# A change to a kernel

A Trainium2 kernel in raw Bass. Each change is traced through the code before it is run; then its result is given, and at the end why.

## The inputs

From the reference program:

~~~python
kernel_name = 'mk_conv_seq_d2_conv_nhwc384_r4_8acd6d'
~~~

The reference program's inputs, by name, type and shape:

~~~text
x: float32 [16, 16, 16, 96]
L0_conv_n1_g: float32 [96]
L0_conv_n1_b: float32 [96]
L0_conv_w_in: float32 [96, 192]
L0_conv_b_in: float32 [192]
L0_conv_k_conv: float32 [3, 3, 1, 192]
L0_conv_on_g: float32 [192]
L0_conv_on_b: float32 [192]
L0_conv_w_out: float32 [192, 96]
L0_conv_b_out: float32 [96]
L0_conv_n2_g: float32 [96]
L0_conv_n2_b: float32 [96]
L0_conv_w1: float32 [96, 384]
L0_conv_b1: float32 [384]
L0_conv_w2: float32 [384, 96]
L0_conv_b2: float32 [96]
L1_conv_norm1_scale: float32 [96]
L1_conv_norm1_bias: float32 [96]
L1_conv_Wu: float32 [96, 96]
L1_conv_bu: float32 [96]
L1_conv_Wg: float32 [96, 96]
L1_conv_bg: float32 [96]
L1_conv_A: float32 [96, 96]
L1_conv_norm2_scale: float32 [96]
L1_conv_norm2_bias: float32 [96]
L1_conv_mlp_w1: float32 [96, 384]
L1_conv_mlp_b1: float32 [384]
L1_conv_mlp_w2: float32 [384, 96]
L1_conv_mlp_b2: float32 [96]
~~~

## The kernel

This version passes the check below. Parts that the changes do not touch are left out, as marked.

~~~python
from contextlib import ExitStack
import concourse.bass as bass
from concourse import mybir
F32 = mybir.dt.float32
F32R = mybir.dt.float32r
ALU = mybir.AluOpType
ACT = mybir.ActivationFunctionType
IMAGES, SIDE, D = 16, 16, 96
INNER, HIDDEN, STEPS = 2 * D, 4 * D, 8
DECAY, GAIN = 0.6, 0.4
P = 128
TOKENS = SIDE * SIDE
TILES = IMAGES // 2
TILE = 2 * TOKENS
CHUNKS = TILE // P
HB = INNER - P
HJ = HIDDEN // P
ROW = SIDE + 1
IMG = ROW * ROW
LEAD = ROW + 1
TAPS = [(dy, dx) for dy in (-1, 0, 1) for dx in (-1, 0, 1)]
EPS0, EPS1 = 1e-5, 1e-6
COLS = (["n1_g", "n1_b", "b_inA", "b_inB"] + [f"kA{t}" for t in range(9)] + [f"kB{t}" for t in range(9)]
# ... lines 24 to 27 left out
def tile_known(t):
    return not isinstance(t, int) or 0 <= t < TILES
def wait(engine, sem, count):
    if not isinstance(count, int) or count > 0:
        engine.wait_ge(sem, count)
def build(nc, x, cols_d, rows_d, w0_d, w1_d, mix_d, ident_d, out):
    x_d = x.rearrange("(t i p) f -> t p i f", i=2, p=P)
    out_d = out.rearrange("(t i p) f -> t p i f", i=2, p=P)
    with ExitStack() as ctx:
        def sb(name, cols, dt=F32, rows=P):
            return ctx.enter_context(nc.sbuf_tensor(name, [rows, cols], dt))
        def sem(name):
            return ctx.enter_context(nc.semaphore(name))
        bank = [ctx.enter_context(nc.psum_tensor(f"bank{b}", [P, 512], F32)) for b in range(8)]
        cols = sb("cols", len(COLS))
        rows = sb("rows", 3 * D)
        w0 = sb("w0", 1248)
        w1 = sb("w1", 960)
        mix = sb("mix", 2 * TOKENS)
        ident = sb("ident", P)
# ... lines 48 to 54 left out
        a_i, a_half, wuT = sb("a_i", D), sb("a_half", D), sb("wuT", D)
        bias = sb("bias", 16)
        brow = sb("brow", D)
        B = {n: bias[:, k:k + 1] for k, n in enumerate(
            ["inA", "inB", "b1_0", "b1_1", "b1_2", "m1_0", "m1_1", "m1_2", "u", "u_neg_half", "g_half", "v_half"])}
        def col(name, n=P):
            k = COLS.index(name)
            return cols[0:n, k:k + 1]
        x_all = sb("x_all", TILES * CHUNKS * D)
        st1, mv1, rs1, ng1 = sb("st1", 24), sb("mv1", 8), sb("rs1", 4), sb("ng1", 4)
        st2, mv2, rs2, ng2 = sb("st2", 24), sb("mv2", 8), sb("rs2", 4), sb("ng2", 4)
        stm, mvm, rsm = sb("stm", 24), sb("mvm", 8), sb("rsm", 4)
        st3, mv3, rs3 = sb("st3", 24), sb("mv3", 8), sb("rs3", 4)
        st4, mv4, rs4, ng4 = sb("st4", 24), sb("mv4", 8), sb("rs4", 4), sb("ng4", 4)
        power, minus, eps0, eps1 = (sb(n, 4) for n in ("power", "minus", "eps0", "eps1"))
        xn1, xn2, xn3, xn4 = (sb(f"xn{k}", CHUNKS * D) for k in (1, 2, 3, 4))
        xc1, xc2, xc3, xc4 = (sb(f"xc{k}", TILE) for k in (1, 2, 3, 4))
        xh1, xh2, xh3, xh4 = (sb(f"xh{k}", TILE, F32R) for k in (1, 2, 3, 4))
        xl1, xl2, xl3, xl4 = (sb(f"xl{k}", TILE, F32R) for k in (1, 2, 3, 4))
        SPAN_A, SPAN_B = LEAD + 2 * IMG + LEAD, LEAD + IMG + LEAD
        pA, pB = sb("pA", SPAN_A), sb("pB", SPAN_B)
        cA, cB = sb("cA", (2 * SIDE + 1) * SIDE), sb("cB", TOKENS)
        local = sb("local", 2 * 2 * INNER)
        mixed = sb("mixed", 2 * 2 * INNER)
        mcA, mcB = sb("mcA", TILE), sb("mcB", TOKENS)
        xb, x2, x2b = sb("xb", CHUNKS * D), sb("x2", CHUNKS * D), sb("x2b", CHUNKS * D)
        hid = sb("hid", HJ * TILE)
        th, nu, vh, q, h8 = (sb(n, TILE) for n in ("th", "nu", "vh", "q", "h8"))
        x4, x4b, y = sb("x4", CHUNKS * D), sb("x4b", CHUNKS * D), sb("y", CHUNKS * D)
        hid1 = sb("hid1", HJ * TILE)
        s = {n: sem(n) for n in (
            "w0_loaded", "w1_loaded", "ones_set", "pads_zero", "prep", "prep_psum",
            "x_loaded", "bn1_step", "mv1_ready", "ln1_step", "xn1_ready", "trx_done", "x1_split", "x1_lo",
            "p_psum", "p_ready", "conv_step", "ltr_done", "local_ready", "mix_done", "mixed_ready",
            "bnm_step", "mvm_ready", "lnm_step", "mtr_done", "mc_ready", "wout_done", "xb_ready", "x2_ready",
            "bn2_step", "mv2_ready", "ln2_step", "xn2_ready", "x2b_ready", "tr2_done", "x2_split", "x2_lo",
            "hid_psum", "gelu_done", "w2_done", "x3_ready",
            "bn3_step", "mv3_ready", "ln3_step", "xn3_ready", "tr3_done", "x3_split", "x3_lo", "ugv_psum",
            "ugv_ready", "bits_set", "seeded", "step_done", "q_ready", "h8_ready", "trh_done", "x4_ready",
            "bn4_step", "mv4_ready", "ln4_step", "xn4_ready", "x4b_ready", "tr4_done", "x4_split", "x4_lo",
            "hid1_psum", "gelu1_done", "m2_done", "y_ready", "y_stored")}
        block = ctx.enter_context(nc.Block())
        def x_tile(t):
            return x_all[:, bass.ts(t, CHUNKS * D)]
        def half(h):
            return slice(h * TOKENS, (h + 1) * TOKENS)
        def rec(k, h):
            return bank[2 * h + k % 2][0:D, 0:TOKENS]
        def run(engine, body, first, steady, after, last):
            for i in range(first, steady):
                body(i)
            with engine.Fori(steady, after) as i:
                body(i)
            for i in range(after, last):
                body(i)
        def run0(engine, body):
            run(engine, body, -2, 2, TILES - 2, TILES + 2)
        def run1(engine, body):
            run(engine, body, -2, 2, TILES - 2, TILES + 2)
        @block.sync
        def _(sp):
            sp.dma_start(x_tile(0).rearrange("p (i f) -> p i f", i=2), x_d[0]).then_inc(s["x_loaded"], 16)
            sp.dma_start(cols[:, :], cols_d).then_inc(s["w0_loaded"], 16)
            sp.dma_start(ident[:, :], ident_d).then_inc(s["w0_loaded"], 16)
            sp.dma_start(w0[:, :], w0_d).then_inc(s["w0_loaded"], 16)
            sp.dma_start(rows[:, :], rows_d.broadcast_to([P, 3 * D])).then_inc(s["w0_loaded"], 16)
            sp.dma_start(mix[:, :].rearrange("p (k n) -> p k n", k=2),
                         mix_d.rearrange("(k p) n -> p k n", p=P)).then_inc(s["w0_loaded"], 16)
            sp.dma_start(w1[:, :], w1_d).then_inc(s["w1_loaded"], 16)
            for t in range(1, TILES):
                sp.wait_ge(s["x_loaded"], 16 * t)
                sp.dma_start(x_tile(t).rearrange("p (i f) -> p i f", i=2), x_d[t]).then_inc(s["x_loaded"], 16)
            with sp.Fori(0, TILES) as t:
                sp.wait_ge(s["y_ready"], t + 1)
                sp.dma_start(out_d[bass.ds(t, 1)].rearrange("t p i f -> (t p) i f"),
                             y[:, :].rearrange("p (i f) -> p i f", i=2)).then_inc(s["y_stored"], 16)
            sp.wait_ge(s["y_stored"], 16 * TILES)
        @block.gpsimd
        def _(pool):
            pool.memset(ones[:, :], 1.0).then_inc(s["ones_set"], 1)
            for constant, value in ((power, -0.5), (minus, -1.0), (eps0, EPS0), (eps1, EPS1)):
                pool.memset(constant[:, :], value).then_inc(s["ones_set"], 1)
            for zeroed in (pA, pB, woB0, woB1):
                pool.memset(zeroed[:, :], 0.0).then_inc(s["pads_zero"], 1)
            pool.wait_ge(s["ones_set"], 5)
            def split_low(lo, v, hi):
                return pool.tensor_tensor(lo[0:D, :], v[0:D, :], hi[0:D, :].bitcast(F32), ALU.subtract)
            def inverse_std(rs, mv, eps, step, done):
                pool.tensor_tensor(rs[:, :], mv[:, 1:8:2], eps[:, :], ALU.add).then_inc(step, 1)
                pool.wait_ge(step, done + 1)
                pool.tensor_tensor(rs[:, :], rs[:, :], power[:, :], ALU.pow).then_inc(step, 1)
            def minus_mean(ng, mv, step):
                pool.tensor_tensor(ng[:, :], mv[:, 0:8:2], minus[:, :], ALU.mult).then_inc(step, 1)
            def normalize(xn, v, ng, rs, ready):
                for k in range(CHUNKS):
                    pool.tensor_scalar(xn[:, k * D:(k + 1) * D], v[:, k * D:(k + 1) * D], ng[:, k:k + 1],
                                       rs[:, k:k + 1], ALU.add, ALU.mult).then_inc(ready, 1)
            def add_row(res, v, row, ready):
                pool.tensor_tensor(res[:, :].rearrange("p (k c) -> p k c", c=D),
                                   v.rearrange("p (k c) -> p k c", c=D),
                                   row.unsqueeze(1).broadcast_to([P, CHUNKS, D]), ALU.add).then_inc(ready, 1)
            def body0(i):
                n, f, m, g = i + 2, i + 1, i - 1, i - 2
                if tile_known(n):
                    pool.wait_ge(s["mv1_ready"], 4 * n + 4)
                    wait(pool, s["xn1_ready"], 4 * n)
                    minus_mean(ng1, mv1, s["ln1_step"])
                    inverse_std(rs1, mv1, eps0, s["ln1_step"], 4 * n + 1)
                    pool.wait_ge(s["ln1_step"], 4 * n + 3)
                    pool.tensor_tensor(ng1[:, :], ng1[:, :], rs1[:, :], ALU.mult).then_inc(s["ln1_step"], 1)
                if tile_known(f):
                    pool.wait_ge(s["x1_split"], 2 * f + 2)
                    wait(pool, s["p_psum"], 2 * f)
                    split_low(xl1, xc1, xh1).then_inc(s["x1_lo"], 1)
                if tile_known(m):
                    pool.wait_ge(s["x_loaded"], 16 * m + 16)
                    if isinstance(i, int) and i == 1:
                        pool.wait_ge(s["prep"], PREP_BROW)
                    wait(pool, s["x2_ready"], 4 * m)
                    add_row(xb, x_tile(m), brow[:, :], s["xb_ready"])
                if tile_known(g):
                    pool.wait_ge(s["x2_split"], 2 * g + 2)
                    wait(pool, s["hid_psum"], 3 * g)
                    split_low(xl2, xc2, xh2).then_inc(s["x2_lo"], 1)
                if tile_known(m):
                    pool.wait_ge(s["mvm_ready"], 4 * m + 4)
                    inverse_std(rsm, mvm, eps0, s["lnm_step"], 2 * m)
                    pool.wait_ge(s["mv2_ready"], 4 * m + 4)
                    minus_mean(ng2, mv2, s["ln2_step"])
                    inverse_std(rs2, mv2, eps0, s["ln2_step"], 3 * m + 1)
                    wait(pool, s["x3_ready"], m)
                    pool.wait_ge(s["ln2_step"], 3 * m + 3)
                    wait(pool, s["tr2_done"], m)
                    add_row(x2b, x2[:, :], rows[:, D:2 * D], s["x2b_ready"])
                    normalize(xn2, x2, ng2, rs2, s["xn2_ready"])
            run0(pool, body0)
            def body1(i):
                n, f, m = i + 2, i + 1, i - 1
                if tile_known(m):
                    pool.wait_ge(s["mv4_ready"], 4 * m + 4)
                    wait(pool, s["xn4_ready"], 4 * m)
                    inverse_std(rs4, mv4, eps1, s["ln4_step"], 2 * m)
                if tile_known(n):
                    pool.wait_ge(s["mv3_ready"], 4 * n + 4)
                    wait(pool, s["xn3_ready"], 4 * n)
                    inverse_std(rs3, mv3, eps1, s["ln3_step"], 2 * n)
                if tile_known(f):
                    pool.wait_ge(s["x3_split"], 2 * f + 2)
                    wait(pool, s["ugv_psum"], 3 * f)
                    split_low(xl3, xc3, xh3).then_inc(s["x3_lo"], 1)
                if tile_known(m):
                    wait(pool, s["y_ready"], m)
                    add_row(x4b, x4[:, :], rows[:, 2 * D:3 * D], s["x4b_ready"])
                    pool.wait_ge(s["x4_split"], 2 * m + 2)
                    wait(pool, s["hid1_psum"], 3 * m)
                    split_low(xl4, xc4, xh4).then_inc(s["x4_lo"], 1)
            run1(pool, body1)
        @block.scalar
        def _(act):
            def split_high(xc, xh, src, done):
                act.activation(xc, src, ACT.Copy).then_inc(done, 1)
                act.activation(xh, src, ACT.Copy).then_inc(done, 1)
            def body0(i):
                n, f, m, g = i + 2, i + 1, i - 1, i - 2
                if tile_known(m):
                    for k in range(2):
                        act.wait_ge(s["ltr_done"], 2 * m + k + 1)
                        if k == 0:
                            wait(act, s["mix_done"], 2 * m)
                        act.activation(local[:, k * 384:(k + 1) * 384], bank[4 + k][:, 0:384],
                                       ACT.Copy).then_inc(s["local_ready"], 1)
                if tile_known(f):
                    act.wait_ge(s["trx_done"], f + 1)
                    wait(act, s["x1_lo"], f)
                    wait(act, s["p_psum"], 2 * f)
                    split_high(xc1[0:D, :].rearrange("c (i p a) -> c i a p", i=2, a=2),
                               xh1[0:D, :].rearrange("c (i p a) -> c i a p", i=2, a=2),
                               bank[0][0:D, :].rearrange("c (i a p) -> c i a p", i=2, a=2), s["x1_split"])
                if tile_known(n):
                    act.wait_ge(s["ln1_step"], 4 * n + 4)
                    act.wait_ge(s["x_loaded"], 16 * n + 16)
                    wait(act, s["trx_done"], n)
                    xt = x_tile(n)
                    for k in range(CHUNKS):
                        act.activation(xn1[:, k * D:(k + 1) * D], xt[:, k * D:(k + 1) * D], ACT.Identity,
                                       bias=ng1[:, k:k + 1], scale=rs1[:, k:k + 1]).then_inc(s["xn1_ready"], 1)
                if tile_known(m):
                    wait(act, s["mtr_done"], m)
                    wait(act, s["mvm_ready"], 4 * m)
                    for a in range(2):
                        act.wait_ge(s["mix_done"], 2 * m + a + 1)
                        act.activation(mixed[:, a * 384:(a + 1) * 384], bank[4 + a][:, 0:384],
                                       ACT.Copy).then_inc(s["mixed_ready"], 1)
                if tile_known(g):
                    act.wait_ge(s["tr2_done"], g + 1)
                    wait(act, s["x2_lo"], g)
                    wait(act, s["hid_psum"], 3 * g)
                    split_high(xc2[0:D, :], xh2[0:D, :], bank[1][0:D, :], s["x2_split"])
                if tile_known(m):
                    act.wait_ge(s["mtr_done"], m + 1)
                    wait(act, s["wout_done"], m)
                    act.activation(mcA[:, :], bank[4][:, :], ACT.Copy).then_inc(s["mc_ready"], 1)
                    act.activation(mcB[:, :], bank[5][:, 0:TOKENS], ACT.Copy).then_inc(s["mc_ready"], 1)
                if tile_known(g):
                    wait(act, s["w2_done"], g)
                    for j in range(HJ):
                        act.wait_ge(s["hid_psum"], 3 * g + j + 1)
                        act.activation(hid[:, j * TILE:(j + 1) * TILE], bank[6 + j % 2][:, :], ACT.Gelu,
                                       bias=B[f"b1_{j}"]).then_inc(s["gelu_done"], 1)
                if tile_known(f):
                    act.wait_ge(s["p_psum"], 2 * f + 2)
                    if isinstance(i, int) and i == -1:
                        act.wait_ge(s["pads_zero"], 4)
                        act.wait_ge(s["prep"], PREP_BIAS0)
                    wait(act, s["conv_step"], 18 * f)
                    inA = pA[:, LEAD:LEAD + 2 * IMG].rearrange("c (i r w) -> c i r w", i=2, w=ROW)
                    act.activation(inA[:, :, 0:SIDE, 0:SIDE],
                                   bank[2][:, :].rearrange("c (i r w) -> c i r w", i=2, w=SIDE),
                                   ACT.Identity, bias=B["inA"]).then_inc(s["p_ready"], 1)
                    inB = pB[:, LEAD:LEAD + IMG].rearrange("c (r w) -> c r w", w=ROW)
                    act.activation(inB[:, 0:SIDE, 0:SIDE],
                                   bank[3][:, 0:TOKENS].rearrange("c (r w) -> c r w", w=SIDE),
                                   ACT.Identity, bias=B["inB"]).then_inc(s["p_ready"], 1)
            act.preload_act_table(ACT.Gelu)
            run0(act, body0)
            def body1(i):
                f, c, m, g = i + 1, i, i - 1, i - 2
                def seed(k):
                    if tile_known(c):
                        for h in range(2):
                            if k != 1:
                                wait(act, s["q_ready"], QS * c + (2 * k - 2 + h if k else h - 1))
                            act.activation(rec(k, h), vh[0:D, half(h)], ACT.Copy).then_inc(s["seeded"], 1)
                def gelu(j):
                    if tile_known(g):
                        if j == 0:
                            wait(act, s["m2_done"], g)
                        act.wait_ge(s["hid1_psum"], 3 * g + j + 1)
                        act.activation(hid1[:, j * TILE:(j + 1) * TILE], bank[M1_BANK[j]][:, :],
                                       ACT.Gelu_apprx_tanh, bias=B[f"m1_{j}"]).then_inc(s["gelu1_done"], 1)
                if tile_known(c):
                    if isinstance(i, int) and i == 0:
                        act.wait_ge(s["bits_set"], 4)
                    act.wait_ge(s["ugv_psum"], 3 * c + 1)
                    wait(act, s["seeded"], 14 * c)
                    act.activation(vh[0:D, :], bank[V_BANK][0:D, :], ACT.Identity,
                                   bias=B["v_half"][0:D]).then_inc(s["ugv_ready"], 1)
                    act.wait_ge(s["ugv_psum"], 3 * c + 2)
                    wait(act, s["q_ready"], QS * c)
                    act.activation(th[0:D, :], bank[G_BANK][0:D, :], ACT.Tanh, bias=B["g_half"][0:D],
                                   scale=0.5).then_inc(s["ugv_ready"], 1)
                    act.wait_ge(s["ugv_ready"], 3 * c + 1)
                seed(0)
                if tile_known(c):
                    act.wait_ge(s["ugv_psum"], 3 * c + 3)
                    wait(act, s["h8_ready"], c)
                    act.activation(nu[0:D, :], bank[U_BANK][0:D, :], ACT.Identity, bias=B["u_neg_half"][0:D],
                                   scale=-0.5).then_inc(s["ugv_ready"], 1)
                seed(1)
                gelu(0)
                gelu(1)
                seed(2)
                gelu(2)
                seed(3)
                if tile_known(f):
                    act.wait_ge(s["tr3_done"], f + 1)
                    wait(act, s["x3_lo"], f)
                    wait(act, s["ugv_psum"], 3 * f)
                    split_high(xc3[0:D, :], xh3[0:D, :], bank[4][0:D, :], s["x3_split"])
                seed(4)
                seed(5)
                if tile_known(m):
                    act.wait_ge(s["tr4_done"], m + 1)
                    wait(act, s["x4_lo"], m)
                    wait(act, s["hid1_psum"], 3 * m)
                    split_high(xc4[0:D, :], xh4[0:D, :], bank[4][0:D, :], s["x4_split"])
                seed(6)
# ... lines 332 to 334 left out
        def _(dve):
            def stats(st, mv, chunk, step, ready, t, between=lambda: None):
                for k in range(CHUNKS):
                    dve.bn_stats(st[:, 6 * k:6 * k + 6], chunk(k)).then_inc(step, 1)
                dve.wait_ge(step, 4 * t + 4)
                between()
                for k in range(CHUNKS):
                    dve.bn_aggr(mv[:, 2 * k:2 * k + 2], st[:, 6 * k:6 * k + 6]).then_inc(ready, 1)
            count = [0]
            def prep(instruction):
                count[0] += 1
                instruction.then_inc(s["prep"], 1)
                return count[0]
            def split_weight(v, hi, lo, width, done):
                dve.wait_ge(s["prep"], done)
                high = prep(dve.tensor_copy(hi[0:D, 0:width], v[0:D, 0:width]))
                dve.wait_ge(s["prep"], high)
                return prep(dve.tensor_tensor(lo[0:D, 0:width], v[0:D, 0:width],
                                              hi[0:D, 0:width].bitcast(F32), ALU.subtract))
            def w0s(name, n=P):
                return w0[0:n, W0[name][0]:W0[name][1]]
            def w1s(name, n=P):
                return w1[0:n, W1[name][0]:W1[name][1]]
            def scaled(res, v, factor, scale2=None):
                return prep(dve.tensor_scalar(res, v, factor, scale2, ALU.mult, ALU.bypass if scale2 is None else ALU.mult))
            def setup0():
# ... lines 361 to 371 left out
                for k, name in enumerate(("inA", "inB", "b1_0", "b1_1", "b1_2")):
                    done = prep(dve.tensor_tensor(B[name], bank[0][:, k:k + 1],
                                                  col({"inA": "b_inA", "inB": "b_inB"}.get(name, name)), ALU.add))
                assert done == PREP_BIAS0
                dve.wait_ge(s["prep_psum"], 2)
                done = prep(dve.tensor_tensor(brow[:, :], bank[1][:, 0:D], rows[:, 0:D], ALU.add))
                assert done == PREP_BROW
                dve.wait_ge(s["prep_psum"], 3)
                dve.wait_ge(s["pads_zero"], 4)
                for res, v, lo, hi in ((woA, woA_f, 0, P), (woB0, woB_f, 0, HB), (woB1, woB_f, HB, P)):
                    done = prep(dve.scalar_tensor_tensor(out=res[lo:hi, :], in0=bank[2][lo:hi, 0:D],
                                                         scalar=-1.0 / INNER, in1=v[lo:hi, :],
                                                         op0=ALU.mult, op1=ALU.add))
                assert done == PREP_WOC
                done = scaled(w1_f[0:D, :], w0s("w1", D), col("n2_g", D))
                done = split_weight(w1_f, w1_h, w1_l, 384, done)
                assert done == PREP_W1
            def setup1():
# ... lines 390 to 395 left out
                dve.wait_ge(s["prep_psum"], 5)
                bu = prep(dve.tensor_tensor(B["u"][0:D], bank[6][0:D, 0:1], col("bu", D), ALU.add))
                assert bu == PREP_BU
                bg = prep(dve.tensor_tensor(B["g_half"][0:D], bank[6][0:D, 1:2], col("bg", D), ALU.add))
                for j in range(HJ):
                    prep(dve.tensor_tensor(B[f"m1_{j}"], bank[6][:, 2 + j:3 + j], col(f"m1_{j}"), ALU.add))
                dve.wait_ge(s["prep"], bg)
                scaled(B["u_neg_half"][0:D], B["u"][0:D], -0.5)
                scaled(B["g_half"][0:D], B["g_half"][0:D], 0.5)
                scaled(w3_f[0:D, 0:2 * D], w1[0:D, 0:2 * D], col("s3", D))
                dve.wait_ge(s["prep_psum"], 6)
                done = scaled(w3_f[0:D, 2 * D:3 * D], bank[5][0:D, 0:D], col("s3", D), 0.5)
                split_weight(w3_f, w3_h, w3_l, 3 * D, done)
                dve.wait_ge(s["prep_psum"], 7)
                scaled(B["v_half"][0:D], bank[7][0:D, 0:1], 0.5)
                done = scaled(m1_f[0:D, :], w1s("m1", D), col("s4", D))
                done = split_weight(m1_f, m1_h, m1_l, 384, done)
                assert done == PREP_ALL
            def body0(i):
                n, c, m, g = i + 2, i, i - 1, i - 2
                def tap(k):
                    if not tile_known(c):
                        return
                    dy, dx = TAPS[k]
                    at = LEAD + dy * ROW + dx
                    srcA = pA[:, at:at + (2 * SIDE + 1) * ROW].rearrange("c (r w) -> c r w", w=ROW)[:, :, 0:SIDE]
                    srcB = pB[:, at:at + SIDE * ROW].rearrange("c (r w) -> c r w", w=ROW)[:, :, 0:SIDE]
                    for grp, (acc, src, kc) in enumerate(((cA, srcA, col(f"kA{k}")), (cB, srcB, col(f"kB{k}")))):
                        acc = acc[:, :].rearrange("c (r w) -> c r w", w=SIDE)
                        if k == 0:
                            dve.wait_ge(s["p_ready"], 2 * c + 1 + grp)
                            dve.tensor_scalar(acc, src, kc, None, ALU.mult).then_inc(s["conv_step"], 1)
                        else:
                            dve.wait_ge(s["conv_step"], 18 * c + 2 * k - 1 + grp)
                            dve.scalar_tensor_tensor(out=acc, in0=src, scalar=kc, in1=acc,
                                                     op0=ALU.mult, op1=ALU.add).then_inc(s["conv_step"], 1)
                if tile_known(c):
                    wait(dve, s["ltr_done"], 2 * c)
                if tile_known(n):
                    dve.wait_ge(s["x_loaded"], 16 * n + 16)
                    wait(dve, s["ln1_step"], 4 * n)
                    xt = x_tile(n)
                    stats(st1, mv1, lambda k: xt[:, k * D:(k + 1) * D], s["bn1_step"], s["mv1_ready"], n,
                          between=lambda: tap(0))
                else:
                    tap(0)
                for k in range(1, 4):
                    tap(k)
                if tile_known(m):
                    dve.wait_ge(s["mixed_ready"], 2 * m + 2)
                    wait(dve, s["lnm_step"], 2 * m)
                    stats(stm, mvm, lambda k: mixed[:, (k % 2) * 384 + (k // 2) * INNER:(k % 2) * 384 + (k // 2 + 1) * INNER],
                          s["bnm_step"], s["mvm_ready"], m, between=lambda: tap(4))
                else:
                    tap(4)
                for k in range(5, 7):
                    tap(k)
                tap(7)
                if tile_known(m):
                    dve.wait_ge(s["xb_ready"], m + 1)
                    dve.wait_ge(s["lnm_step"], 2 * m + 2)
                    wait(dve, s["xn2_ready"], 4 * m)
                    wait(dve, s["x2b_ready"], m)
                    dve.wait_ge(s["wout_done"], m + 1)
                    for k in range(CHUNKS):
                        dve.scalar_tensor_tensor(out=x2[:, k * D:(k + 1) * D], in0=bank[1][:, k * D:(k + 1) * D],
                                                 scalar=rsm[:, k:k + 1], in1=xb[:, k * D:(k + 1) * D],
                                                 op0=ALU.mult, op1=ALU.add).then_inc(s["x2_ready"], 1)
                    wait(dve, s["ln2_step"], 3 * m)
                    dve.wait_ge(s["x2_ready"], 4 * m + 4)
                    stats(st2, mv2, lambda k: x2[:, k * D:(k + 1) * D], s["bn2_step"], s["mv2_ready"], m,
                          between=lambda: tap(8))
                else:
                    tap(8)
                if tile_known(g):
                    dve.wait_ge(s["x2b_ready"], g + 1)
                    dve.wait_ge(s["w2_done"], g + 1)
                    dve.tensor_tensor(x_tile(g), bank[0][:, 0:384], x2b[:, :], ALU.add).then_inc(s["x3_ready"], 1)
            body0(-2)
            setup0()
# ... lines 476 to 478 left out
            def body1(i):
                n, c, m, g = i + 2, i, i - 1, i - 2
                def step(k):
                    if tile_known(c):
                        for h in range(2):
                            dve.wait_ge(s["step_done"], 14 * c + 2 * k + h + 1)
                            dve.scalar_tensor_tensor(out=q[0:D, half(h)], in0=th[0:D, half(h)], scalar=1.0,
                                                     in1=rec(k, h), op0=ALU.add, op1=ALU.mult)\
                               .then_inc(s["q_ready"], 1)
                def normalize(xn, v, mv, rs, ready):
                    for k in range(CHUNKS):
                        dve.tensor_scalar(xn[:, k * D:(k + 1) * D], v[:, k * D:(k + 1) * D],
                                          mv[:, 2 * k:2 * k + 1], rs[:, k:k + 1],
                                          ALU.subtract, ALU.mult).then_inc(ready, 1)
                if tile_known(c):
                    dve.wait_ge(s["ugv_ready"], 3 * c + 3)
                    dve.scalar_tensor_tensor(out=q[0:D, :], in0=th[0:D, :], scalar=1.0, in1=nu[0:D, :],
                                             op0=ALU.add, op1=ALU.mult).then_inc(s["q_ready"], 1)
                if tile_known(m):
                    dve.wait_ge(s["trh_done"], m + 1)
                    wait(dve, s["xn4_ready"], 4 * m)
                    wait(dve, s["x4b_ready"], m)
                    dve.tensor_tensor(x4[:, :], bank[4][:, 0:384], x_tile(m), ALU.add).then_inc(s["x4_ready"], 1)
                    wait(dve, s["ln4_step"], 2 * m)
                    dve.wait_ge(s["x4_ready"], m + 1)
# ... lines 504 to 523 left out
                if tile_known(g):
                    dve.wait_ge(s["x4b_ready"], g + 1)
                    wait(dve, s["y_stored"], 16 * g)
                    dve.wait_ge(s["m2_done"], g + 1)
                    dve.tensor_tensor(y[:, :], bank[V_BANK][:, 0:384], x4b[:, :], ALU.add).then_inc(s["y_ready"], 1)
                step(5)
                if tile_known(n):
# ... lines 531 to 534 left out
                if tile_known(c):
                    wait(dve, s["trh_done"], c)
                    dve.wait_ge(s["q_ready"], QS * c + QS)
                    dve.scalar_tensor_tensor(out=h8[0:D, :], in0=nu[0:D, :], scalar=-2.0, in1=q[0:D, :],
                                             op0=ALU.mult, op1=ALU.add).then_inc(s["h8_ready"], 1)
            run1(dve, body1)
        @block.tensor
        def _(pe):
            def wc0(name, lo=0, hi=None, n=P):
                a, b = W0[name]
                return w0[0:n, a + lo:b if hi is None else a + hi]
            def wc1(name, lo=0, hi=None, n=P):
                a, b = W1[name]
                return w1[0:n, a + lo:b if hi is None else a + hi]
# ... lines 549 to 564 left out
            def setup1():
                pe.wait_ge(s["w1_loaded"], 16)
                pe.transpose(bank[4][0:D, 0:D], wc1("Wu", n=D), ident[0:D, 0:D]).then_inc(s["prep_psum"], 1)
                pe.matmul(bank[6][0:D, 0:1], wc1("Wu", n=D), col("c3", D), start=True, stop=True)
                pe.matmul(bank[6][0:D, 1:2], wc1("Wg", n=D), col("c3", D), start=True, stop=True)
                for j in range(HJ):
                    last = pe.matmul(bank[6][:, 2 + j:3 + j], wc1("m1", j * P, (j + 1) * P, D), col("c4", D),
                                     start=True, stop=True)
                last.then_inc(s["prep_psum"], 1)
# ... lines 574 to 576 left out
                pe.matmul(bank[7][0:D, 0:1], a_i[0:D, :], B["u"][0:D], start=True, stop=True).then_inc(s["prep_psum"], 1)
            def transposes(dst, src, done):
                for k in range(CHUNKS):
                    last = pe.transpose(dst[0:D, k * P:(k + 1) * P], src[:, k * D:(k + 1) * D], ident[:, :])
                last.then_inc(done, 1)
            def three_passes(dst, wh, wl, xh, xl, first=True, last=True):
                pe.matmul(dst, wh, xh, start=first, stop=False)
                pe.matmul(dst, wh, xl, start=False, stop=False)
                return pe.matmul(dst, wl, xh, start=False, stop=last)
            def body0(i):
                f, m, g = i + 1, i - 1, i - 2
                if isinstance(i, int) and i == 1:
                    pe.wait_ge(s["prep"], PREP_ALL)
                def w1(j):
                    if tile_known(g):
                        if j == 0:
                            pe.wait_ge(s["x2_lo"], g + 1)
                            pe.wait_ge(s["x2_split"], 2 * g + 2)
                        wait(pe, s["gelu_done"], 3 * g + max(j - 1, 0))
                        w = slice(P * j, P * (j + 1))
                        three_passes(bank[6 + j % 2][:, :], w1_h[0:D, w], w1_l[0:D, w], xh2[0:D, :], xl2[0:D, :])\
                            .then_inc(s["hid_psum"], 1)
                if tile_known(m):
                    pe.wait_ge(s["conv_step"], 18 * m + 18)
                    wait(pe, s["mc_ready"], 2 * m)
                    for k in range(2):
                        for part, src in enumerate((cA[:, k * P:(k + 1) * P], cB[:, k * P:(k + 1) * P],
                                                    cA[:, 272 + k * P:272 + (k + 1) * P])):
                            last = pe.transpose(bank[4 + k][:, part * P:(part + 1) * P], src, ident[:, :])
                        last.then_inc(s["ltr_done"], 1)
                if tile_known(f):
                    pe.wait_ge(s["xn1_ready"], 4 * f + 4)
                    wait(pe, s["x3_ready"], f - 3)
                    if isinstance(i, int) and i == -1:
                        pe.wait_ge(s["prep"], PREP_BIAS0)
                    transposes(bank[0], xn1, s["trx_done"])
                if tile_known(m):
                    pe.wait_ge(s["local_ready"], 2 * m + 2)
                    for a in range(2):
                        for k in range(2):
                            last = pe.matmul(bank[4 + a][:, 0:384],
                                             mix[:, k * TOKENS + a * P:k * TOKENS + (a + 1) * P],
                                             local[:, k * 384:(k + 1) * 384], start=(k == 0), stop=(k == 1))
                        last.then_inc(s["mix_done"], 1)
                if tile_known(g):
                    pe.wait_ge(s["xn2_ready"], 4 * g + 4)
                    pe.wait_ge(s["x2_ready"], 4 * g + 4)
                    transposes(bank[1], xn2, s["tr2_done"])
                if tile_known(f):
                    pe.wait_ge(s["x1_lo"], f + 1)
                    pe.wait_ge(s["x1_split"], 2 * f + 2)
                    if isinstance(i, int) and i == -1:
                        pe.wait_ge(s["prep"], PREP_WOC)
                    wait(pe, s["p_ready"], 2 * f)
                    three_passes(bank[2][:, :], wi_h[0:D, 0:P], wi_l[0:D, 0:P], xh1[0:D, :], xl1[0:D, :])\
                        .then_inc(s["p_psum"], 1)
                    for im in range(2):
                        w = slice(P * (im + 1), P * (im + 2))
                        x_ = slice(TOKENS * im, TOKENS * (im + 1))
                        last = three_passes(bank[3][:, 0:TOKENS], wi_h[0:D, w], wi_l[0:D, w], xh1[0:D, x_],
                                            xl1[0:D, x_], first=(im == 0), last=(im == 1))
                    last.then_inc(s["p_psum"], 1)
                if tile_known(m):
                    pe.wait_ge(s["mixed_ready"], 2 * m + 2)
                    for im in range(2):
                        for a in range(2):
                            src = mixed[:, a * 384 + 2 * P * im:a * 384 + 2 * P * im + P]
                            k = 2 * im + a
                            pe.transpose(bank[4][:, k * P:(k + 1) * P], src, ident[:, :])
                    for a in range(2):
                        last = pe.transpose(bank[5][:, a * P:(a + 1) * P], mixed[:, a * 384 + P:a * 384 + 2 * P],
                                            ident[:, :])
                    last.then_inc(s["mtr_done"], 1)
                w1(0)
                if tile_known(m):
                    pe.wait_ge(s["mc_ready"], 2 * m + 2)
                    wait(pe, s["x2_split"], 2 * m)
                    for k in range(CHUNKS):
                        im, a = k // 2, k % 2
                        pe.matmul(bank[1][:, k * D:(k + 1) * D], mcA[:, k * P:(k + 1) * P], woA[:, :],
                                  start=True, stop=False)
                        last = pe.matmul(bank[1][:, k * D:(k + 1) * D], mcB[:, a * P:(a + 1) * P],
                                         (woB0, woB1)[im][:, :], start=False, stop=True)
                    last.then_inc(s["wout_done"], 1)
                w1(1)
                w1(2)
                if tile_known(g):
                    if tile_known(f):
                        pe.wait_ge(s["x1_split"], 2 * f + 2)
                    for j in range(HJ):
                        pe.wait_ge(s["gelu_done"], 3 * g + j + 1)
                        for k in range(CHUNKS):
                            last = pe.matmul(bank[0][:, k * D:(k + 1) * D],
                                             hid[:, j * TILE + k * P:j * TILE + (k + 1) * P],
                                             wc0("w2", j * D, (j + 1) * D), start=(j == 0 and k == 0),
                                             stop=(j == HJ - 1), skip_group_check=True)
                    last.then_inc(s["w2_done"], 1)
# ... lines 674 to 678 left out
            pe.wait_ge(s["x3_ready"], TILES)
            pe.wait_ge(s["p_ready"], 2 * TILES)
            for k in range(2):
                for h in range(2):
                    pe.matmul(rec(k, h), a_half[0:D, :], xc1[0:D, half(h)], start=True, stop=True)\
                      .then_inc(s["bits_set"], 1)
            def body1(i):
                f, c, m, g = i + 1, i, i - 1, i - 2
                def step(k):
                    if tile_known(c):
                        for h in range(2):
                            pe.wait_ge(s["seeded"], 14 * c + 2 * k + h + 1)
                            pe.wait_ge(s["q_ready"], QS * c + max(2 * k + h, 1))
                            pe.matmul(rec(k, h), a_half[0:D, :], q[0:D, half(h)], start=False, stop=True,
                                      skip_group_check=True).then_inc(s["step_done"], 1)
                def ugv(k):
                    if tile_known(f):
                        if k == 0:
                            pe.wait_ge(s["x3_lo"], f + 1)
                            pe.wait_ge(s["x3_split"], 2 * f + 2)
                            wait(pe, s["y_ready"], f - 2)
                        w = slice((2, 1, 0)[k] * D, ((2, 1, 0)[k] + 1) * D)
                        three_passes(bank[(V_BANK, G_BANK, U_BANK)[k]][0:D, :], w3_h[0:D, w], w3_l[0:D, w],
                                     xh3[0:D, :], xl3[0:D, :]).then_inc(s["ugv_psum"], 1)
                def m1(j):
                    if tile_known(g):
                        if j == 0:
                            pe.wait_ge(s["x4_lo"], g + 1)
                            pe.wait_ge(s["x4_split"], 2 * g + 2)
                        if tile_known(c):
                            pe.wait_ge(s["ugv_ready"], 3 * c + j + 1)
                        elif j == 0:
                            pe.wait_ge(s["y_ready"], g)
                        w = slice(P * j, P * (j + 1))
                        three_passes(bank[M1_BANK[j]][:, :], m1_h[0:D, w], m1_l[0:D, w], xh4[0:D, :], xl4[0:D, :])\
                            .then_inc(s["hid1_psum"], 1)
                def m2(j):
                    if tile_known(g):
                        pe.wait_ge(s["gelu1_done"], 3 * g + j + 1)
                        for k in range(CHUNKS):
                            last = pe.matmul(bank[V_BANK][:, k * D:(k + 1) * D],
                                             hid1[:, j * TILE + k * P:j * TILE + (k + 1) * P],
                                             wc1("m2", j * D, (j + 1) * D), start=(j == 0 and k == 0),
                                             stop=(j == HJ - 1), skip_group_check=True)
                        if j == HJ - 1:
                            last.then_inc(s["m2_done"], 1)
# ... lines 725 to 758 left out
QS = 2 * STEPS - 1
V_BANK, G_BANK, U_BANK = M1_BANK = 7, 5, 6
PREP_WOUT = 4
PREP_WIN = 7
PREP_BIAS0 = 12
PREP_BROW = 13
PREP_WOC = 16
PREP_W1 = 19
PREP_WUT = 22
PREP_BU = 23
PREP_ALL = 37
VECTORS = {
# ... lines 771 to 773 left out
def kernel(**inputs):
# ... lines 775 to 779 left out
    def put(name, v):
        cols[:len(v), COLS.index(name)] = v
    def put_inner(name, v):
        k = {"k": lambda g: name.replace("?", g)}["k"]
        put(k("A"), v[:P])
        put(k("B"), np.concatenate([v[P:], v[P:]]))
# ... lines 786 to 805 left out
    w1 = np.zeros((P, 960), np.float32)
# ... lines 807 to 811 left out
    at = np.arange(SIDE)
# ... lines 813 to 819 left out
    args = [nc.dram_tensor(f"in_{n}", v.shape, F32, kind="ExternalInput").ap() for n, v in arrays.items()]
    out = nc.dram_tensor("out", (IMAGES * P, 2 * D), F32, kind="ExternalOutput").ap()
# ... lines 822 to 825 left out
~~~

## The check

Each version is built for the chip and then run in the instruction-level simulator with its race detector on. The run must end, and the outputs must be finite and agree with the reference within bounds. A version can fail by a data race, a semaphore race, a deadlock, NaN or inf, wrong values, a read of memory that it has not written, or a refusal by the build. The simulator fills memory that was never written with NaN and refuses most reads of bytes that still belong to an earlier tile.

## Change 1, to the kernel above

~~~diff
--- before.py
+++ after.py
@@ -111,6 +111,13 @@
             run(engine, body, -2, 2, TILES - 2, TILES + 2)
         def run1(engine, body):
             run(engine, body, -2, 2, TILES - 2, TILES + 2)
+        def tap_views(k):
+            dy, dx = TAPS[k]
+            at = LEAD + dy * ROW + dx
+            shifted = (pA[:, at:at + (2 * SIDE + 1) * ROW], pB[:, at:at + SIDE * ROW])
+            return [(acc[:, :].rearrange("c (r w) -> c r w", w=SIDE),
+                     src.rearrange("c (r w) -> c r w", w=ROW)[:, :, 0:SIDE])
+                    for acc, src in zip((cA, cB), shifted)]
         @block.sync
         def _(sp):
             sp.dma_start(x_tile(0).rearrange("p (i f) -> p i f", i=2), x_d[0]).then_inc(s["x_loaded"], 16)
@@ -155,6 +162,10 @@
                                    row.unsqueeze(1).broadcast_to([P, CHUNKS, D]), ALU.add).then_inc(ready, 1)
             def body0(i):
                 n, f, m, g = i + 2, i + 1, i - 1, i - 2
+                if tile_known(f):
+                    pool.wait_ge(s["x1_split"], 2 * f + 2)
+                    wait(pool, s["p_psum"], 2 * f)
+                    split_low(xl1, xc1, xh1).then_inc(s["x1_lo"], 1)
                 if tile_known(n):
                     pool.wait_ge(s["mv1_ready"], 4 * n + 4)
                     wait(pool, s["xn1_ready"], 4 * n)
@@ -162,10 +173,6 @@
                     inverse_std(rs1, mv1, eps0, s["ln1_step"], 4 * n + 1)
                     pool.wait_ge(s["ln1_step"], 4 * n + 3)
                     pool.tensor_tensor(ng1[:, :], ng1[:, :], rs1[:, :], ALU.mult).then_inc(s["ln1_step"], 1)
-                if tile_known(f):
-                    pool.wait_ge(s["x1_split"], 2 * f + 2)
-                    wait(pool, s["p_psum"], 2 * f)
-                    split_low(xl1, xc1, xh1).then_inc(s["x1_lo"], 1)
                 if tile_known(m):
                     pool.wait_ge(s["x_loaded"], 16 * m + 16)
                     if isinstance(i, int) and i == 1:
@@ -230,14 +237,6 @@
                     split_high(xc1[0:D, :].rearrange("c (i p a) -> c i a p", i=2, a=2),
                                xh1[0:D, :].rearrange("c (i p a) -> c i a p", i=2, a=2),
                                bank[0][0:D, :].rearrange("c (i a p) -> c i a p", i=2, a=2), s["x1_split"])
-                if tile_known(n):
-                    act.wait_ge(s["ln1_step"], 4 * n + 4)
-                    act.wait_ge(s["x_loaded"], 16 * n + 16)
-                    wait(act, s["trx_done"], n)
-                    xt = x_tile(n)
-                    for k in range(CHUNKS):
-                        act.activation(xn1[:, k * D:(k + 1) * D], xt[:, k * D:(k + 1) * D], ACT.Identity,
-                                       bias=ng1[:, k:k + 1], scale=rs1[:, k:k + 1]).then_inc(s["xn1_ready"], 1)
                 if tile_known(m):
                     wait(act, s["mtr_done"], m)
                     wait(act, s["mvm_ready"], 4 * m)
@@ -255,6 +254,14 @@
                     wait(act, s["wout_done"], m)
                     act.activation(mcA[:, :], bank[4][:, :], ACT.Copy).then_inc(s["mc_ready"], 1)
                     act.activation(mcB[:, :], bank[5][:, 0:TOKENS], ACT.Copy).then_inc(s["mc_ready"], 1)
+                if tile_known(n):
+                    act.wait_ge(s["ln1_step"], 4 * n + 4)
+                    act.wait_ge(s["x_loaded"], 16 * n + 16)
+                    wait(act, s["trx_done"], n)
+                    xt = x_tile(n)
+                    for k in range(CHUNKS):
+                        act.activation(xn1[:, k * D:(k + 1) * D], xt[:, k * D:(k + 1) * D], ACT.Identity,
+                                       bias=ng1[:, k:k + 1], scale=rs1[:, k:k + 1]).then_inc(s["xn1_ready"], 1)
                 if tile_known(g):
                     wait(act, s["w2_done"], g)
                     for j in range(HJ):
@@ -275,6 +282,11 @@
                     act.activation(inB[:, 0:SIDE, 0:SIDE],
                                    bank[3][:, 0:TOKENS].rearrange("c (r w) -> c r w", w=SIDE),
                                    ACT.Identity, bias=B["inB"]).then_inc(s["p_ready"], 1)
+                    wait(act, s["ltr_done"], 2 * f)
+                    for grp in range(2):
+                        act.wait_ge(s["p_ready"], 2 * f + 1 + grp)
+                        acc, src = tap_views(0)[grp]
+                        act.activation(acc, src, ACT.Copy, scale=col(("kA0", "kB0")[grp])).then_inc(s["conv_step"], 1)
             act.preload_act_table(ACT.Gelu)
             run0(act, body0)
             def body1(i):
@@ -416,30 +428,19 @@
                 def tap(k):
                     if not tile_known(c):
                         return
-                    dy, dx = TAPS[k]
-                    at = LEAD + dy * ROW + dx
-                    srcA = pA[:, at:at + (2 * SIDE + 1) * ROW].rearrange("c (r w) -> c r w", w=ROW)[:, :, 0:SIDE]
-                    srcB = pB[:, at:at + SIDE * ROW].rearrange("c (r w) -> c r w", w=ROW)[:, :, 0:SIDE]
-                    for grp, (acc, src, kc) in enumerate(((cA, srcA, col(f"kA{k}")), (cB, srcB, col(f"kB{k}")))):
-                        acc = acc[:, :].rearrange("c (r w) -> c r w", w=SIDE)
-                        if k == 0:
-                            dve.wait_ge(s["p_ready"], 2 * c + 1 + grp)
-                            dve.tensor_scalar(acc, src, kc, None, ALU.mult).then_inc(s["conv_step"], 1)
-                        else:
-                            dve.wait_ge(s["conv_step"], 18 * c + 2 * k - 1 + grp)
-                            dve.scalar_tensor_tensor(out=acc, in0=src, scalar=kc, in1=acc,
-                                                     op0=ALU.mult, op1=ALU.add).then_inc(s["conv_step"], 1)
-                if tile_known(c):
-                    wait(dve, s["ltr_done"], 2 * c)
+                    for grp, (acc, src) in enumerate(tap_views(k)):
+                        dve.wait_ge(s["conv_step"], 18 * c + 2 * k - 1 + grp)
+                        dve.scalar_tensor_tensor(out=acc, in0=src, scalar=col(f"k{'AB'[grp]}{k}"), in1=acc,
+                                                 op0=ALU.mult, op1=ALU.add).then_inc(s["conv_step"], 1)
                 if tile_known(n):
                     dve.wait_ge(s["x_loaded"], 16 * n + 16)
                     wait(dve, s["ln1_step"], 4 * n)
                     xt = x_tile(n)
                     stats(st1, mv1, lambda k: xt[:, k * D:(k + 1) * D], s["bn1_step"], s["mv1_ready"], n,
-                          between=lambda: tap(0))
+                          between=lambda: tap(1))
                 else:
-                    tap(0)
-                for k in range(1, 4):
+                    tap(1)
+                for k in range(2, 4):
                     tap(k)
                 if tile_known(m):
                     dve.wait_ge(s["mixed_ready"], 2 * m + 2)
@@ -647,7 +648,6 @@
                         last = pe.transpose(bank[5][:, a * P:(a + 1) * P], mixed[:, a * 384 + P:a * 384 + 2 * P],
                                             ident[:, :])
                     last.then_inc(s["mtr_done"], 1)
-                w1(0)
                 if tile_known(m):
                     pe.wait_ge(s["mc_ready"], 2 * m + 2)
                     wait(pe, s["x2_split"], 2 * m)
@@ -658,6 +658,7 @@
                         last = pe.matmul(bank[1][:, k * D:(k + 1) * D], mcB[:, a * P:(a + 1) * P],
                                          (woB0, woB1)[im][:, :], start=False, stop=True)
                     last.then_inc(s["wout_done"], 1)
+                w1(0)
                 w1(1)
                 w1(2)
                 if tile_known(g):
~~~

### Trace

1. The diff, hunk by hunk.
- `tap_views(k)` is added. It builds (accumulator, shifted source) pairs for `cA`/`pA` and `cB`/`pB`.
- Pool `body0`: `split_low(xl1, xc1, xh1)` moves above the LN1 block (`x1_split`, `p_psum`, `x1_lo`; `ln1_step`).
- ACT `body0`: the `xn1` block moves from after `x1_split` to after `mc_ready`.
- ACT `body0`: after the two `p_ready` writes, a new tap 0 for tile f waits `ltr_done` and `p_ready`, writes `cA`/`cB` and increments `conv_step`.
- DVE `body0`: tap 0, its `p_ready` waits and the `ltr_done` wait go. Taps 1 to 8 stay, and tap 1 is placed inside the first `stats`.
- PE `body0`: `w1(0)` moves after the `wout` matmuls (banks 6 and 1).

2. `tap_views`. `at` and the slices match the removed lines: for k=0, `at` = 18-17-1 = 0, `srcA` is 33 rows of 17 trimmed to 16, and `cA` is 33x16. Tap 8 has `at` = 36; its 561 columns end at 597, against SPAN_A = 18+578+18 = 614. For `pB`, 36+272 = 308 against 325. In bounds.

3. Pool move. Can putting `x1_split` first starve LN1? At i=-2, f=-1 is skipped and LN1 runs for tile 0. At i=-1, `x1_split` >= 2 needs ACT's `split_high` for tile 0, which needs `trx_done` >= 1, and so `xn1` of tile 0, written by ACT at i=-2 from Pool's LN1 at i=-2. A middle trip, i=3, needs `xn1` of tile 4, written at i=2. Each dependency lies in an earlier trip or earlier in the same trip. `xl1` reuse keeps `wait(pool, s["p_psum"], 2 * f)`. Closed.

4. ACT `xn1` move. At i=3 (n=5) it waits `ln1_step` >= 24, given by Pool after `split_low` of tile 4. Before it, ACT waits `mtr_done` >= 3. PE reaches that after the input matmuls of tile 4, which need `x1_lo` >= 5 from Pool's first block. Nothing there needs `xn1` of tile 5. Pool's LN1 needs `mv1` of tile 5 from DVE, which comes after tap 1 of tile 3, whose tap 0 ACT issued at i=2. `xn1` is overwritten only after `trx_done` >= 5, which PE gives at i=3. Closed.

5. PE move. `w1(0)` needs `x2_lo` of tile g, which no longer delays `wout`. Bank 1 is protected by `wait(pe, s["x2_split"], 2 * m)`: at i=3 it requires 4, which covers tile g=1, whose transposes occupied bank 1. Banks 6 and 7 keep the `gelu_done` waits. ACT's gelu follows `mc` and `xn1`, and neither of those waits for `hid_psum`. Closed.

6. New ACT tap: can its wait deadlock? At i=3, f=4 it waits `ltr_done` >= 8, from PE's transposes of tile 3 at PE trip 4. Those need `conv_step` >= 72, the last tap of tile 3 at DVE trip 3, and `mc_ready` >= 6, given by ACT earlier at i=3. DVE trip 3 needs `mixed_ready`, `xb_ready` and `wout_done` of tile 2; ACT's share precedes its tap at i=3. PE trip 3 ends with `w2`, needing gelus that ACT issues before the tap. No cycle. For f=0 the count 0 skips the wait. At i=7, f=8 is unknown and the block is skipped.

7. New ACT tap: operands and bytes. Input and output are SBUF fp32, and the scale is a [128,1] column. The Trainium skill (ScalarE activation page) gives ACTIVATE a scale as an immediate or a per-partition pointer. It does not say whether Copy restricts that. `cols` is resident by then: DVE's bias adds read it, and ACT waited `PREP_BIAS0`. Pads of `pA` are covered by `pads_zero` >= 4. The interior writes are covered by `p_ready` >= 2f+1+grp. Old `cA`/`cB` readers are covered by `ltr_done` >= 2f, and the next overwrite of `pA` by `conv_step` >= 18f.

8. DVE taps now share `conv_step` with ACT. In tile c the order of increments used to be one engine's: A0, B0, A1, B1 and so on, all issued by DVE. The waits are `dve.wait_ge(s["conv_step"], 18 * c + 2 * k - 1 + grp)`. Now A0 and B0 come from ACT and the rest from DVE. Does the count still name the particular producer?

9. By hand, c=0, k=1.
- grp 0 waits for 1. Only A0 can give it, since DVE increments nothing before this wait, so tap 1 on `cA` is ordered after ACT's A0.
- DVE issues A1, which increments `conv_step` on completion.
- grp 1 waits for 2. The values that reach 2 are A0+B0 (ACT) or A0+A1 (ACT then DVE).

B0 is issued on ACT after A0, but nothing in DVE waits for B0 itself. The wait for `p_ready` >= 2c+2 that grp 1 once had is gone, and even that covered `pB`, not `cB`.

10. Is B0 ordered before A1 by something else? ACT issues A0, waits `p_ready` >= 2f+2 (already met by its own earlier activation), then issues B0. DVE may start A1 as soon as A0 is done, so A1 and B0 run side by side on two independent engines. The architecture page states that the engines run in parallel and are ordered only by semaphores. Any schedule in which A1 finishes first lets DVE run tap 1 on `cB`, reading `cB` and `pB` while ACT still writes `cB`. Durations make B0 (256 elements) likely to end before A1 (528 elements), but that is not an order.

11. The same at c=4. The base is 72: grp 0 waits 73 and grp 1 waits 74, which is met by 72+A0+B0 or 72+A0+A1. After grp 1 passes early, the wait 75 for A2 can also be met by A0, A1, B1 without B0. Every tile repeats the ambiguity. PE's wait 18m+18 counts all eighteen and stays unique.

12. Values if the likely timing holds: tap 0 is `src * k` on ACT in fp32 with zero bias, so the arithmetic is the same sum, and DVE's later taps add in place. No numerical fault shows. `conv_step` totals 18 per tile as before.

13. Weighing. Steps 3 to 6 close the reorderings, and step 7 leaves only the Copy scale unsettled. Step 9 remains: `conv_step` >= 18c+2 can be met by two different pairs of increments from two engines, first at tile 0. The unordered `cB` accesses are its consequence and show as a data race only on a schedule where B0 is late. The ambiguity of the semaphore is present on every schedule, so the forecast is a semaphore race on `conv_step`, ahead of a data race on `cB`.

Verdict before the run: it fails with a semaphore race (chance of passing: 10 in 100).

### Result

The version failed with a semaphore race.

~~~text
SemaphoreRace: DVE (I-1164) waits for semaphore $116 conv_step >= 2, which can be met by Activation (I-475) (incremented it to 2) and also by DVE (I-1162) (incremented it to 3): on hardware the wait may pass after either.
~~~

## Trying a fix

Step 9 found this. I-1164 is the `cB` wait of tap 1 at c=0; Activation I-475 is B0, incrementing to 2, and DVE I-1162 is A1, incrementing to 3. A1 must follow both tap 0 increments, so its own wait has to count 18c+2.

~~~diff
--- before.py
+++ after.py
@@ -430,5 +430,5 @@
                         return
                     for grp, (acc, src) in enumerate(tap_views(k)):
-                        dve.wait_ge(s["conv_step"], 18 * c + 2 * k - 1 + grp)
+                        dve.wait_ge(s["conv_step"], 18 * c + max(2 * k - 1 + grp, 2))
                         dve.scalar_tensor_tensor(out=acc, in0=src, scalar=col(f"k{'AB'[grp]}{k}"), in1=acc,
                                                  op0=ALU.mult, op1=ALU.add).then_inc(s["conv_step"], 1)
~~~

Tap 1 now waits for 18c+2 before A1, a count only A0 and B0 can give, so A1 comes after both and the `cB` accesses are ordered. From tap 2 on every count is as before, and the total stays 18. ACT issues both tap 0 writes one trip before DVE needs them, so no new cycle appears. The remaining risk is a second fault among the moved blocks, hidden until now. Chance of passing: 87 in 100.

The patched version passed the check.

The run confirms that waiting for both tap 0 increments before A1 cures the fault; the patched version was not run on a chip. "A1 must follow both tap 0 increments" holds only while the `cB` wait of tap 1 counts 18c+2: the data of A1 need A0 alone. By the rule below, A1 could keep its wait for 18c+1 if that `cB` wait counted 18c+3, which only A0, B0 and A1 together reach; this was not run. So the patch gives up the overlap of tap 1 on `cA` with B0. ACT keeps tap 0, and the moved blocks stay but were not tested singly.

## Why change 1 failed

The deciding rule: an increment that a `>=` wait did not count, but that could stand in for one that it counted, is safe only when it is ordered after the wait, or after the increments that the wait counted. A1 came after A0, but after neither B0 nor the wait on `cB`.

Before the change DVE issued A0, B0 and A1 itself, so its queue put A1 after both.

On a chip (not run) harm is possible: engines run in parallel and synchronize only through semaphores (Trainium skill, architecture page), so DVE could update `cB` before ACT wrote it.

The trace in hindsight. The deciding steps are 9 and 10: they hold against the message and the printed lines. Step 11's 75 recounts as 72+2*2-1, and its A0, A1, B1 set does reach it. Steps 4 and 6, and the try's claim that ACT issues tap 0 one trip before DVE needs it, lean on DVE trips, and steps 3 to 6 on PE trips, whose launching lines are left out. Step 7's doubt about Copy with a per-partition scale is settled for the build and simulator only, since the patched version keeps `ACT.Copy, scale=col(`. The cycles ruled out in steps 3 to 6 fit that pass too. No second fault showed.

To carry over. When part of a counted chain moves to another engine while still incrementing the chain's semaphore, list for each intermediate wait every set of increments that can reach its value; if a set without the producer's increment can reach it, whichever engine the substitute comes from, the wait does not order that producer.
